# A change to a kernel

A Trainium2 kernel in raw Bass. Each change is traced through the code before it is run; then its result is given, and at the end why.

## The inputs

From the reference program:

~~~python
kernel_name = 'mk_decoder_postln_d1_seqx_r8_25d5a0'
~~~

The reference program's inputs, by name, type and shape:

~~~text
x: float32 [32, 128, 128]
ctx_1024: float32 [32, 128, 128]
L0_attn_Wq: float32 [128, 128]
L0_attn_bq: float32 [128]
L0_attn_Wk: float32 [128, 128]
L0_attn_bk: float32 [128]
L0_attn_Wv: float32 [128, 128]
L0_attn_bv: float32 [128]
L0_xattn_Wq: float32 [128, 128]
L0_xattn_Wk: float32 [128, 128]
L0_xattn_Wv: float32 [128, 128]
L0_xattn_Wo: float32 [128, 128]
L0_ffn_gate_w: float32 [8, 128]
L0_ffn_gate_b: float32 [8]
L0_ffn_w1: float32 [8, 128, 256]
L0_ffn_b1: float32 [8, 256]
L0_ffn_w2: float32 [8, 256, 128]
L0_ffn_b2: float32 [8, 128]
~~~

## The kernel

This version passes the check below. Parts that the changes do not touch are left out, as marked.

~~~python
import concourse.bass as bass
from concourse import mybir
from contextlib import ExitStack
F32 = mybir.dt.float32
BF16 = mybir.dt.bfloat16
F32R = mybir.dt.float32r
ALU = mybir.AluOpType
ACT = mybir.ActivationFunctionType
AX = mybir.AxisListType.X
P = 128
EPS = 1e-5
MASKED = -1e30
LOWEST = -3e38
def decoder_layer(nc, x, x_t, ctx_t, w_qkv, b_qkv, xwq_t, xwk_t, xwv_t, xwo_t, gate_t, gate_b, w1, b1, w2, b2, out):
    NB, S, D = x.shape
    E, _, HID = w1.shape
    GB = 2
    T = GB * S
    NG = NB // GB
    NH, DH = 16, 8
    NJ = NH // 2
    QUADS = NH // 4
    UNITS = GB * QUADS
    LAG = 2
    SCALE = float(DH) ** -0.5
    NHB = HID // P
    K_OUT = 32
    Q_PART = [0, 0, 0, 1, 1, 2]
    K_PART = [0, 1, 2, 0, 1, 0]
    TERMS = len(Q_PART)
# ... lines 31 to 35 left out
    with ExitStack() as ctx:
        def sb(name, shape, dt=F32):
            return ctx.enter_context(nc.sbuf_tensor(name, shape, dt))
        def sem(name):
            return ctx.enter_context(nc.semaphore(name))
        ident = sb("ident", [P, P])
# ... lines 42 to 45 left out
        m_tmp = sb("m_tmp", [P, 1], BF16)
# ... lines 47 to 56 left out
        xwq_s = sb("xwq_s", [P, D])
        xwk_s = sb("xwk_s", [P, D])
# ... lines 59 to 62 left out
        w1_s = sb("w1_s", [P, E, HID])
        w1_hi = sb("w1_hi", [P, E, HID], F32R)
        w1_lo = sb("w1_lo", [P, E, HID], F32R)
        b1_s = sb("b1_s", [P, E, NHB])
        w2_s = sb("w2_s", [P, E, NHB, D])
        b2_s = sb("b2_s", [P, D])
        x_s = sb("x_s", [P, GB, D])
        xT_s = sb("xT_s", [P, T])
# ... lines 71 to 76 left out
        eqT = sb("eqT", [P, T])
        gh = sb("gh", [P, GB, 2, D])
        r_s = sb("r_s", [P, GB, D])
        r1 = sb("r1", [P, GB, D])
        x1 = sb("x1", [P, 2, GB, D])
# ... lines 82 to 92 stand in the diff
        mT = sb("mT", [2 * 3 * NMR, S], BF16)
        at = sb("at", [P, 3, 4, S])
        oT = sb("oT", [P, GB, QUADS, S])
        rden = sb("rden", [P, GB, NH])
        on = sb("on", [P, GB, D])
        onT = sb("onT", [P, GB, S])
        r2 = sb("r2", [P, GB, D])
        x2 = sb("x2", [P, GB, D])
        x2T = sb("x2T", [P, T])
        x2_hi = sb("x2_hi", [P, T], F32R)
        x2_lo = sb("x2_lo", [P, T], F32R)
        lg = sb("lg", [P, GB, 2 * E])
        top = sb("top", [P, GB, 8])
        two = sb("two", [P, GB, 8])
        rep = sb("rep", [P, GB, 2 * E])
        chosen = sb("chosen", [P, GB, E])
        lsh = sb("lsh", [P, GB, E])
# ... lines 110 to 112 left out
        gmul = sb("gmul", [P, GB, E])
        gates = sb("gates", [P, GB, P])
        gT = sb("gT", [P, GB, S])
        hs = sb("hs", [P, 2, NHB, T])
        acc = sb("acc", [P, GB, D])
# ... lines 118 to 122 left out
        W = [ctx.enter_context(nc.psum_tensor(f"W{n}", [P, 512], F32)) for n in range(5)]
        HB = [ctx.enter_context(nc.psum_tensor(f"HB{n}", [P, 512], F32)) for n in range(2)]
        YB = ctx.enter_context(nc.psum_tensor("YB", [P, 512], F32))
        const_step, dve_set, consts_ready = sem("const_step"), sem("dve_set"), sem("consts_ready")
        bias_in, bias_step, bias_ready = sem("bias_in"), sem("bias_step"), sem("bias_ready")
        attn_w_in, xattn_w_in, expert_w_in = sem("attn_w_in"), sem("xattn_w_in"), sem("expert_w_in")
        w1_hi_done, w1_lo_done = sem("w1_hi_done"), sem("w1_lo_done")
# ... lines 130 to 148 stand in the diff
        veps_done = [sem(f"veps{n}_done") for n in range(3)]
        rstd_done = [sem(f"rstd{n}_done") for n in range(3)]
        def wait(eng, s, value):
            if not (isinstance(value, int) and value <= 0):
                eng.wait_ge(s, value)
        def hold(eng, s, value):
            at_least = value if isinstance(value, int) else eng.snap(eng.to_reg(value))
            eng.wait_ge(consts_ready, 1)
            eng.wait_ge(s, at_least)
        def waits(eng, *pairs):
            known = [(s, v if isinstance(v, int) else eng.snap(eng.to_reg(v))) for s, v in pairs]
            for s, v in known:
                wait(eng, s, v)
        def turn(t, par, do):
# ... lines 163 to 200 stand in the diff
                turn(t, t % 2, do)
            with eng.Fori(LOOP[0], LOOP[1] - 1, 2) as t:
                turn(t, LOOP[0] % 2, do)
# ... lines 204 to 209 left out
        def _(sp):
            def load_tokens(g):
                wait(sp, qkv_ps, g * GB)
                sp.dma_start(xT_s[:, :], x_t[:, bass.ds(g * T, T)]).then_inc(xT_in, 16)
# ... lines 214 to 220 stand in the diff
                    sp.wait_ge(mT_done, g + 1)
                    for n in range(2):
                        sp.dma_start(q_zb[M_ROW + 3 * n:M_ROW + 3 * n + 3, n, :, :, :].rearrange("p j b s -> p (j b s)"),
# ... lines 224 to 240 stand in the diff
            load_tokens(0)
            load_context(0)
            sp.dma_start(xwk_s[:, :], xwk_t).then_inc(xattn_w_in, 16)
            sp.dma_start(xwv_s[:, :], xwv_t).then_inc(xattn_w_in, 16)
            sp.dma_start(xwq_s[:, :], xwq_t).then_inc(xattn_w_in, 16)
            sp.dma_start(xwo_s[:, :], xwo_t).then_inc(xattn_w_in, 16)
            sp.wait_ge(dve_set, 3)
            sp.dma_start(gate_s[:, 0:E], gate_t).then_inc(expert_w_in, 16)
            sp.dma_start(b2_s[0:E, :], b2).then_inc(expert_w_in, 16)
            sp.dma_start(b1_s[:, :, :], b1).then_inc(expert_w_in, 16)
            sp.dma_start(w1_s[:, :, :], w1.rearrange("e d h -> d e h")).then_inc(expert_w_in, 16)
            sp.dma_start(w2_s[:, :, :, :], w2.rearrange("e (n p) o -> p e n o", p=P)).then_inc(expert_w_in, 16)
            sp.wait_ge(consts_ready, 1)
            pipeline(sp, do)
        @block.gpsimd
        def _(pool):
            pool.dma_start(bias_bc[:, :], b_qkv.rearrange("(o n) -> o n", o=1).broadcast_to([P, 3 * D])).then_inc(bias_in, 16)
# ... lines 258 to 277 left out
            pool.affine_select(out=m_tmp[:, :], in_=m_tmp[:, :], compare_op=ALU.is_ge, fill=0.0,
                               base=M_ROW + 5, pattern=[[0, 1]], channel_multiplier=-1).then_inc(const_step, 1)
            pool.affine_select(out=par_tmp[:, :], in_=par_tmp[:, :], compare_op=ALU.is_ge, fill=0.0,
                               base=DH - 1, pattern=[[PAIR, P // PAIR]], channel_multiplier=-1).then_inc(const_step, 1)
            def inverse_deviation(g, n):
                pool.wait_ge(mv_done[n], g + 1)
                pool.tensor_tensor(veps[n][:, :], mv[n][:, :, 1], eps_s[:, :], ALU.add).then_inc(veps_done[n], 1)
                pool.wait_ge(veps_done[n], g + 1)
                pool.tensor_tensor(rstd[n][:, :], veps[n][:, :], mhalf[:, :], ALU.pow).then_inc(rstd_done[n], 1)
            def do(step, g, par, *more):
# ... lines 288 to 300 stand in the diff
            pipeline(pool, do)
# ... lines 302 to 315 stand in the diff
                        if b == 0:
                            wait(act, eqT_ps, g)
                            wait(act, kv_done, GB * g)
                            wait(act, x1_done, GB * g)
                        for n in range(2):
                            act.activation(eqk[:, b, n, :], W[3 + b][:, n * D:n * D + D], ACT.Exp, bias=nmax1[:, b, n:n + 1],
                                           accum_out=sum1[:, b, n:n + 1]).then_inc(e_done, 1)
# ... lines 323 to 329 stand in the diff
                    act.wait_ge(eqT_ps, g + 1)
                    act.activation(eqT[:, :], W[0][:, 0:T], ACT.Copy).then_inc(eqT_done, 1)
                    act.wait_ge(mk_ps, g + 1)
                    act.activation(mkkv[:, :, 0, :], W[1][:, 0:T].rearrange("p (b d) -> p b d", b=GB), ACT.Copy).then_inc(mk_done, 1)
# ... lines 334 to 371 stand in the diff
            pipeline(act, do)
# ... lines 373 to 421 stand in the diff
                        mm(W[3 + b][:, 0:3 * D], ones_b[:, :], bias_m[:, :], start=False, stop=True).then_inc(qkv_ps, 1)
                elif step == "score_maxima":
                    if more[0] == 0:
# ... lines 425 to 440 stand in the diff
                    pe.wait_ge(gates_done, g + 1)
                    for b in range(GB):
                        last = nc.tensor.transpose(W[2][:, b * S:b * S + S], gates[:, b, :], ident[:, :])
                    last.then_inc(gT_ps, 1)
                    pe.wait_ge(gT_done, g + 1)
                    for b in range(GB):
                        last = mm(W[2][:, T + b * D:T + b * D + D], gT[:, b, :], b2_s[:, :], start=True, stop=True)
                    last.then_inc(b2_ps, 1)
                elif step == "landmarks":
                    pe.wait_ge(e_done, 2 * GB * (g + 1))
                    wait(pe, nm_done, UNITS * g)
                    for b in range(GB):
                        last = nc.tensor.transpose(W[0][:, b * S:b * S + S], eqk[:, b, 0, :], ident[:, :])
                    last.then_inc(eqT_ps, 1)
                    pe.wait_ge(kn_done, GB * (g + 1))
                    mm(W[1][:, 0:T], pairs[:, :], kn[:, :, :], start=True, stop=True).then_inc(mk_ps, 1)
# ... lines 457 to 461 left out
                elif step == "key_products":
                    pe.wait_ge(mk_done, g + 1)
                    pe.wait_ge(eqT_done, g + 1)
                    pe.wait_ge(kv_done, GB * (g + 1))
                    for b in range(GB):
                        last = mm(W[0][:, b * 2 * D:(b + 1) * 2 * D], kn[:, b, :], mkkv[:, b, :, :], start=True, stop=True)
                    last.then_inc(gh_ps, 1)
                elif step == "combine_products":
                    pe.wait_ge(gh_done, g + 1)
                    for b in range(GB):
                        last = mm(W[1][:, b * D:b * D + D], gh[:, b, 0, :], gh[:, b, 1, :], start=True, stop=True)
                    last.then_inc(r_ps, 1)
                elif step == "self_output":
                    pe.wait_ge(r_done, g + 1)
                    wait(pe, mT_done, g)
# ... lines 477 to 493 stand in the diff
                        if not (isinstance(g, int) and g + 1 >= NG):
# ... lines 495 to 508 stand in the diff
                            v = u - LAG
                            b, quad = v // QUADS, v % QUADS
                            pe.wait_ge(sel_done, UNITS * g + v + 1)
                            for c in range(4):
                                last = mm(W[2 + b][K_OUT * c:K_OUT * c + K_OUT, quad * S:quad * S + S],
                                          vaug[:, b, 4 * quad + c, :], at[:, v % 3, c, :], start=True, stop=True,
                                          tile_position=(0, K_OUT * c))
                            last.then_inc(av_ps, 1)
                elif step == "project_v":
                    wait(pe, exp_done, UNITS * g)
                    for b in range(GB):
# ... lines 520 to 545 stand in the diff
        def _(dve):
            fills = [(ones_b, 1.0), (gate_s, 0.0), (b2_s, 0.0), (q_dn, 0.0), (vaug, 0.0), (gates, 0.0),
                     (two, LOWEST), (lg, LOWEST), (nm_p, 0.0)]
            for tile, value in fills:
                dve.memset(tile[tuple(slice(None) for _ in tile.shape)], value).then_inc(dve_set, 1)
# ... lines 551 to 557 stand in the diff
            dve.wait_ge(bias_in, 16)
            dve.tensor_copy(bias_p[:, 0, :], bias_bc[:, :]).then_inc(bias_step, 1)
            dve.wait_ge(bias_step, 1)
            dve.tensor_tensor(bias_r[:, :], bias_bc[:, :], bias_p[:, 0, :], ALU.subtract).then_inc(bias_step, 1)
# ... lines 562 to 564 left out
            dve.tensor_tensor(bias_p[:, 2, :], bias_r[:, :], bias_p[:, 1, :], ALU.subtract).then_inc(bias_step, 1)
            dve.tensor_scalar(bias_t[:, 0, :], bias_p[:, 0, :], ident[:, 0:1], None, ALU.mult).then_inc(bias_step, 1)
            dve.wait_ge(bias_step, 5)
# ... lines 568 to 574 stand in the diff
                hold(dve, stats_done[n], g + 1)
# ... lines 576 to 596 stand in the diff
                    dve.tensor_tensor(lg[:, :, 0:E], W[2][:, 0:T].rearrange("p (b e) -> p b e", b=GB)[:, :, 0:E],
                                      gateb_s[:, :].unsqueeze(1).broadcast_to([P, GB, E]), ALU.add).then_inc(lg_done, 1)
                    hold(dve, lg_done, g + 1)
                    for b in range(GB):
                        dve.max(top[:, b, :], lg[:, b, 0:E]).then_inc(top_step, 1)
# ... lines 602 to 631 stand in the diff
                    for b in range(GB):
                        dve.wait_ge(qkv_ps, GB * g + b + 1)
                        wait(dve, e_done, 2 * GB * g)
                        dve.tensor_reduce(nmax1[:, b, :], W[3 + b][:, 0:2 * D].rearrange("p (n d) -> p n d", n=2), AX, ALU.max,
                                          negate=True).then_inc(nmax_done, 1)
                elif step == "spread_q":
                    dve.wait_ge(q_in, 16 * TERMS * (g + 1))
                    wait(dve, st_ps, UNITS * g)
# ... lines 640 to 646 stand in the diff
                                          ALU.max, negate=True).then_inc(nm_done, 1)
                elif step == "split_maxima":
                    dve.wait_ge(nm_done, UNITS * (g + 1))
                    wait(dve, mT_ps, g)
                    src = nm[:, :, :, :].rearrange("p n j b -> p n (j b)")
                    res = nm_r[:, :, :, :].rearrange("p n j b -> p n (j b)")
                    dve.tensor_copy(nm_p[:, :, 0, :], src).then_inc(nm_step, 1)
                    dve.wait_ge(nm_step, 4 * g + 1)
                    dve.tensor_tensor(res, src, nm_p[:, :, 0, :], ALU.subtract).then_inc(nm_step, 1)
# ... lines 656 to 658 left out
                    dve.tensor_tensor(nm_p[:, :, 2, :], res, nm_p[:, :, 1, :], ALU.subtract).then_inc(nm_step, 1)
                elif step == "landmarks":
                    for b in range(GB):
                        dve.wait_ge(e_done, 2 * GB * g + 2 * b + 2)
                        dve.reciprocal(rs1[:, b, :], sum1[:, b, :]).then_inc(rs1_done, 1)
                        dve.wait_ge(rs1_done, GB * g + b + 1)
                        dve.tensor_scalar(kn[:, b, :], eqk[:, b, 1, :], rs1[:, b, 1:2], None, ALU.mult).then_inc(kn_done, 1)
# ... lines 666 to 674 stand in the diff
                    for b in range(GB):
# ... lines 676 to 693 stand in the diff
                        dve.wait_ge(rden_done, GB * g + b + 1)
# ... lines 695 to 711 stand in the diff
def kernel(**inputs):
    import numpy as _np
# ... lines 714 to 719 left out
    def by_parity(w):
        return w.T.reshape(d, 8, 2, 8).transpose(0, 2, 3, 1).reshape(d, d)
    laid = {
        "x": a["x"],
        "x_t": a["x"].reshape(nb * s, d).T,
        "ctx_t": a["ctx_1024"].reshape(nb * s, d).T,
# ... lines 726 to 748 left out
~~~

## The check

Each version is built for the chip and then run in the instruction-level simulator with its race detector on. The run must end, and the outputs must be finite and agree with the reference within bounds. A version can fail by a data race, a semaphore race, a deadlock, NaN or inf, wrong values, a read of memory that it has not written, or a refusal by the build. The simulator fills memory that was never written with NaN and refuses most reads of bytes that still belong to an earlier tile.

## Change 1, to the kernel above

~~~diff
--- before.py
+++ after.py
@@ -82,11 +82,11 @@
         x1T = sb("x1T", [P, T])
         cT_s = sb("cT_s", [P, T])
         vaug = sb("vaug", [P, GB, NH, K_OUT])
-        parts = sb("parts", [P, 3, 2, T], BF16)
-        rest = sb("rest", [P, 2 * T])
+        parts = sb("parts", [P, 2, 3, T], BF16)
+        rest = sb("rest", [P, 2, T])
         q_dn = sb("q_dn", [P, NJ, GB, S], BF16)
         q_zb = sb("q_zb", [P, 2, NJ, GB, S], BF16)
-        k_dn = sb("k_dn", [P, NJ, GB, S], BF16)
+        k_dn = sb("k_dn", [P, 2, NJ, GB, S], BF16)
         nm = sb("nm", [P, 2, NJ, GB])
         nm_r = sb("nm_r", [P, 2, NJ, GB])
         nm_p = sb("nm_p", [P, 2, 3, NMR], BF16)
@@ -130,19 +130,19 @@
         x_in, xT_in, cT_in, q_in, k_in, m_in = (sem(n) for n in ("x_in", "xT_in", "cT_in", "q_in", "k_in", "m_in"))
         gateb_in_stores = sem("gateb_in_stores")
         qkv_ps, mk_ps, eqT_ps, gh_ps, r_ps, attn_ps = (sem(n) for n in ("qkv_ps", "mk_ps", "eqT_ps", "gh_ps", "r_ps", "attn_ps"))
-        x1T_ps, kp_ps, qp_ps, v_ps = (sem(n) for n in ("x1T_ps", "kp_ps", "qp_ps", "v_ps"))
+        x1T_ps, kq_ps, v_ps = (sem(n) for n in ("x1T_ps", "kq_ps", "v_ps"))
         s_ps, mT_ps, st_ps, av_ps, oo_ps, onT_ps, y_ps = (sem(n) for n in ("s_ps", "mT_ps", "st_ps", "av_ps", "oo_ps", "onT_ps", "y_ps"))
         x2T_ps, lg_ps, gT_ps, b2_ps, h_ps, ye_ps = (sem(n) for n in ("x2T_ps", "lg_ps", "gT_ps", "b2_ps", "h_ps", "ye_ps"))
         e_done, mk_done, eqT_done, r_done, x1T_done = (sem(n) for n in ("e_done", "mk_done", "eqT_done", "r_done", "x1T_done"))
         p1_done, p2_done, exp_done, oT_done, onT_done, mT_done = (sem(n) for n in ("p1_done", "p2_done", "exp_done", "oT_done", "onT_done", "mT_done"))
-        x2T_done, x2_hi_done, eg_done, gT_done, h0_done = (sem(n) for n in ("x2T_done", "x2_hi_done", "eg_done", "gT_done", "h0_done"))
+        x2T_done, x2_hi_done, eg_done, gT_done, h_done = (sem(n) for n in ("x2T_done", "x2_hi_done", "eg_done", "gT_done", "h_done"))
         nmax_done, rs1_done, kn_done, kv_done, gh_done, r1_done, x1_done = (
             sem(n) for n in ("nmax_done", "rs1_done", "kn_done", "kv_done", "gh_done", "r1_done", "x1_done"))
         vaug_done, rest_done, p3_done, q_zb_done, nm_done, nm_step = (
             sem(n) for n in ("vaug_done", "rest_done", "p3_done", "q_zb_done", "nm_done", "nm_step"))
         rden_done, on_done, r2_done, x2_done, x2_lo_done = (sem(n) for n in ("rden_done", "on_done", "r2_done", "x2_done", "x2_lo_done"))
         lg_done, top_step, sum_step, gates_done, acc0_done = (sem(n) for n in ("lg_done", "top_step", "sum_step", "gates_done", "acc0_done"))
-        h1_done, acc_done, o_done = sem("h1_done"), sem("acc_done"), sem("o_done")
+        acc_done, o_done = sem("acc_done"), sem("o_done")
         stats_done = [sem(f"stats{n}_done") for n in range(3)]
         mv_done = [sem(f"mv{n}_done") for n in range(3)]
         sel_done = sem("sel_done")
@@ -163,38 +163,70 @@
             def run(step, back, *more):
                 if not isinstance(t, int) or 0 <= t - back < NG:
                     do(step, t - back, (par + back) % 2, *more)
+            run("project", 0)
+            run("score_maxima", 1, 0)
+            run("score_maxima", 1, 1)
+            run("transpose_x2", 2)
+            run("score_maxima", 1, 2)
+            run("load_next", -1)
+            run("score_maxima", 1, 3)
             run("gate_logits", 2)
-            run("expert_start", 2)
-            run("project", 0)
-            run("spread_q", 1)
-            run("score_maxima", 1, 0, UNITS // 2)
+            run("hidden", 2, 0)
+            run("score_maxima", 1, 4)
+            run("top_two", 2)
+            run("hidden", 2, 1)
+            run("score_maxima", 1, 5)
+            run("weigh", 2)
+            run("score_maxima", 1, 6)
+            run("gates", 2)
+            run("score_maxima", 1, 7)
+            run("split_maxima", 1)
+            run("expert_out", 2, 0)
+            run("landmarks", 0)
             run("gate_bias", 2)
-            run("expert", 2, 0)
-            run("score_maxima", 1, UNITS // 2, UNITS)
-            run("split_maxima", 1)
-            run("landmarks", 0)
-            run("expert", 2, 1)
+            run("hidden", 2, 2)
             run("send_maxima", 1)
-            run("load_next", -1)
             run("key_products", 0)
-            run("expert", 2, 2)
+            run("project_k", 0)
+            run("expert_out", 2, 1)
             run("combine_products", 0)
-            run("expert", 2, 3)
+            run("hidden", 2, 3)
             run("self_output", 0)
-            run("attend", 1, 0, UNITS // 2 + 1)
-            run("expert", 2, 4)
-            run("project_q_k", 0)
-            run("attend", 1, UNITS // 2 + 1, UNITS + LAG)
-            run("expert", 2, 5)
-            run("split_q_k", 0)
-            run("stack_q_k", 0)
-            run("normalise", 1)
+            run("expert_out", 2, 2)
+            run("split_k", 0)
+            run("attend", 1, 0)
+            run("attend", 1, 1)
+            run("hidden", 2, 4)
+            run("attend", 1, 2)
+            run("expert_out", 2, 3)
+            run("norm_x1", 0)
+            run("attend", 1, 3)
+            run("hidden", 2, 5)
+            run("transpose_x1", 0)
+            run("attend", 1, 4)
+            run("expert_out", 2, 4)
+            run("project_q", 0)
+            run("attend", 1, 5)
+            run("hidden", 2, 6)
+            run("split_q", 0)
+            run("attend", 1, 6)
+            run("normalise", 1, 0)
+            run("expert_out", 2, 5)
+            run("attend", 1, 7)
+            run("transpose_on", 1, 0)
+            run("attend", 1, 8)
+            run("hidden", 2, 7)
+            run("cross_output", 1, 0)
+            run("attend", 1, 9)
+            run("expert_out", 2, 6)
+            run("normalise", 1, 1)
             run("project_v", 0)
-            run("expert", 2, 6)
-            run("cross_output", 1)
-            run("expert", 2, 7)
-            run("expert_end", 2)
-            run("transpose_x2", 1)
+            run("transpose_on", 1, 1)
+            run("expert_out", 2, 7)
+            run("cross_output", 1, 1)
+            run("norm_x2", 1)
+            run("spread_q", 0)
+            run("norm_out", 2)
         LOOP = (3, NG - 1)
         def pipeline(eng, do):
             for t in range(LOOP[0]):
@@ -214,7 +246,7 @@
                 wait(sp, r1_done, g * GB)
                 sp.dma_start(x_s[:, :, :], x[bass.ds(g * GB, GB), :, :].rearrange("b s d -> s b d")).then_inc(x_in, 16)
             def load_context(g):
-                waits(sp, (v_ps, g), (kp_ps, g))
+                waits(sp, (v_ps, g), (kq_ps, 2 * g))
                 sp.dma_start(cT_s[:, :], ctx_t[:, bass.ds(g * T, T)]).then_inc(cT_in, 16)
             def do(step, g, par, *more):
                 if step == "send_maxima":
@@ -224,17 +256,20 @@
                                      mT[3 * NMR * n:3 * NMR * (n + 1), :]).then_inc(m_in, 16)
                 elif step == "load_next" and not (isinstance(g, int) and g == 0):
                     load_tokens(g)
-                elif step == "stack_q_k":
-                    waits(sp, (q_zb_done, 2 * g), (st_ps, UNITS * g), (p1_done, g + 1))
+                elif step in ("split_k", "split_q"):
+                    q = step == "split_q"
+                    if q:
+                        waits(sp, (q_zb_done, 2 * g), (p1_done, 2 * g + 2))
+                    else:
+                        waits(sp, (st_ps, UNITS * (g - 1)), (p1_done, 2 * g + 1))
                     for part, done in ((0, None), (1, p2_done), (2, p3_done)):
                         if done:
-                            sp.wait_ge(done, g + 1)
+                            sp.wait_ge(done, 2 * g + 1 + q)
                         for n in range(TERMS):
                             rows = slice(PAIR * n, PAIR * n + PAIR)
-                            if Q_PART[n] == part:
-                                sp.dma_start(q_dn[rows, :, :, :].rearrange("d j b s -> d j (b s)"), parts[:, part, 0, :]).then_inc(q_in, 16)
-                            if K_PART[n] == part:
-                                sp.dma_start(k_dn[rows, :, :, :].rearrange("d j b s -> d j (b s)"), parts[:, part, 1, :]).then_inc(k_in, 16)
+                            if (Q_PART if q else K_PART)[n] == part:
+                                dst = q_dn[rows, :, :, :] if q else k_dn[rows, par, :, :, :]
+                                sp.dma_start(dst.rearrange("d j b s -> d j (b s)"), parts[:, q, part, :]).then_inc(q_in if q else k_in, 16)
                 elif step == "project_v" and not (isinstance(g, int) and g == NG - 1):
                     load_context(g + 1)
             sp.dma_start(wqkv_s[:, :].rearrange("p (w n) -> p w n", w=3), w_qkv.rearrange("w p n -> p w n")).then_inc(attn_w_in, 16)
@@ -288,13 +323,13 @@
                 if step == "self_output":
                     inverse_deviation(g, 0)
                 elif step == "attend":
-                    for u in range(max(more[0] - 1, 0), min(more[1] - 1, UNITS)):
+                    for u in [more[0] - 1] if 1 <= more[0] <= UNITS else []:
                         hold(pool, exp_done, UNITS * g + u + 1)
                         pool.affine_select(out=at[:, u % 3, :, :], in_=at[:, u % 3, :, :], compare_op=ALU.is_ge, fill=0.0,
                                            base=0, pattern=[[0, 4], [1, S]], channel_multiplier=-1).then_inc(sel_done, 1)
-                elif step == "cross_output":
+                elif step == "norm_x2":
                     inverse_deviation(g, 1)
-                elif step == "expert_end":
+                elif step == "norm_out":
                     inverse_deviation(g, 2)
                     hold(pool, o_done, GB * (g + 1))
                     pool.dma_start(out[bass.ds(g * GB, GB), :, :].rearrange("b s d -> s b d"), o_s[:, :, :]).then_inc(gateb_in_stores, 16)
@@ -302,14 +337,12 @@
             pool.wait_ge(gateb_in_stores, 16 * (NG + 1))
         @block.scalar
         def _(act):
-            def hidden(g, e):
-                act.wait_ge(h_ps, E * g + e + 1)
-                act.activation(hs[:, e % 2, 0, :], HB[e % 2][:, 0:T], ACT.Relu, bias=b1_s[:, e, 0:1]).then_inc(h0_done, 1)
             def do(step, g, par, *more):
-                if step == "expert_start":
-                    hidden(g, 0)
-                elif step == "expert" and more[0] < E - 1:
-                    hidden(g, more[0] + 1)
+                if step == "hidden":
+                    e = more[0]
+                    act.wait_ge(h_ps, E * g + e + 1)
+                    for n in range(NHB):
+                        act.activation(hs[:, e % 2, n, :], HB[e % 2][:, n * T:n * T + T], ACT.Relu, bias=b1_s[:, e, n:n + 1]).then_inc(h_done, 1)
                 elif step == "project":
                     for b in range(GB):
                         act.wait_ge(nmax_done, GB * g + b + 1)
@@ -323,7 +356,7 @@
                 elif step == "gate_bias":
                     act.wait_ge(gT_ps, g + 1)
                     act.activation(gT[:, :, :], W[2][:, 0:T].rearrange("p (b s) -> p b s", b=GB), ACT.Copy).then_inc(gT_done, 1)
-                elif step == "gate_logits":
+                elif step == "weigh":
                     act.wait_ge(top_step, 7 * g + 6)
                     act.activation(eg[:, :, :], lsh[:, :, :], ACT.Exp).then_inc(eg_done, 1)
                 elif step == "landmarks":
@@ -334,38 +367,43 @@
                 elif step == "send_maxima":
                     act.wait_ge(mT_ps, g + 1)
                     act.activation(mT[:, :], W[2][0:2 * 3 * NMR, 0:S // 2].bitcast(BF16), ACT.Copy).then_inc(mT_done, 1)
+                elif step == "key_products":
+                    act.wait_ge(gh_ps, g + 1)
+                    act.activation(gh[:, :, :, :], W[0][:, :].rearrange("p (b n d) -> p b n d", b=GB, n=2), ACT.Copy).then_inc(gh_done, 1)
                 elif step == "combine_products":
                     act.wait_ge(r_ps, g + 1)
                     act.activation(r_s[:, :, :], W[1][:, 0:T].rearrange("p (b d) -> p b d", b=GB), ACT.Copy).then_inc(r_done, 1)
-                elif step == "project_q_k":
+                elif step == "transpose_x1":
                     act.wait_ge(x1T_ps, g + 1)
                     act.activation(x1T[:, :], W[4][:, 0:T], ACT.Copy).then_inc(x1T_done, 1)
-                elif step == "split_q_k":
-                    act.wait_ge(kp_ps, g + 1)
-                    act.wait_ge(qp_ps, g + 1)
-                    wait(act, q_in, 16 * TERMS * g)
-                    wait(act, k_in, 16 * TERMS * g)
-                    act.activation(parts[:, 0, :, :], W[4][:, :].rearrange("p (n t) -> p n t", n=2), ACT.Copy).then_inc(p1_done, 1)
-                    act.wait_ge(rest_done, g + 1)
-                    act.activation(parts[:, 1, :, :], rest[:, :].rearrange("p (n t) -> p n t", n=2), ACT.Copy).then_inc(p2_done, 1)
+                elif step in ("split_k", "split_q"):
+                    q = step == "split_q"
+                    act.wait_ge(kq_ps, 2 * g + 1 + q)
+                    wait(act, q_in if q else k_in, 16 * TERMS * g)
+                    act.activation(parts[:, q, 0, :], W[4][:, T * q:T * q + T], ACT.Copy).then_inc(p1_done, 1)
+                    act.wait_ge(rest_done, 2 * g + 1 + q)
+                    act.activation(parts[:, q, 1, :], rest[:, q, :], ACT.Copy).then_inc(p2_done, 1)
                 elif step == "attend":
-                    for u in range(more[0], min(more[1], UNITS)):
+                    for u in more if more[0] < UNITS else []:
                         act.wait_ge(st_ps, UNITS * g + u + 1)
                         wait(act, av_ps, UNITS * g + u - 2)
                         act.activation(at[:, u % 3, :, :], W[u % 2][:, :].rearrange("p (h s) -> p h s", h=4),
                                        ACT.Exp, scale=SCALE).then_inc(exp_done, 1)
                 elif step == "normalise":
-                    for b in range(GB):
+                    for b in more:
                         act.wait_ge(av_ps, UNITS * g + QUADS * (b + 1))
                         act.activation(oT[:, b, :, :], W[2 + b][:, :].rearrange("p (c s) -> p c s", c=QUADS), ACT.Copy).then_inc(oT_done, 1)
-                elif step == "cross_output":
-                    for b in range(GB):
+                elif step == "transpose_on":
+                    for b in more:
                         act.wait_ge(onT_ps, GB * g + b + 1)
                         act.activation(onT[:, b, :], W[2 + b][:, 0:S], ACT.Copy).then_inc(onT_done, 1)
+                elif step == "project_v":
+                    act.wait_ge(v_ps, g + 1)
+                    act.activation(vaug[:, :, :, 0:DH], W[0][:, 0:T].rearrange("p (b h d) -> p b h d", b=GB, h=NH), ACT.Copy).then_inc(vaug_done, 1)
                 elif step == "transpose_x2":
                     act.wait_ge(x2T_ps, g + 1)
-                    act.activation(x2_hi[:, :], W[1][:, 0:T], ACT.Copy).then_inc(x2_hi_done, 1)
-                    act.activation(x2T[:, :], W[1][:, 0:T], ACT.Copy).then_inc(x2T_done, 1)
+                    act.activation(x2_hi[:, :], W[2][:, 0:T], ACT.Copy).then_inc(x2_hi_done, 1)
+                    act.activation(x2T[:, :], W[2][:, 0:T], ACT.Copy).then_inc(x2T_done, 1)
             act.wait_ge(consts_ready, 1)
             act.wait_ge(expert_w_in, 16 * 5)
             act.activation(w1_hi[:, :, :], w1_s[:, :, :], ACT.Copy).then_inc(w1_hi_done, 1)
@@ -373,49 +411,41 @@
         @block.tensor
         def _(pe):
             mm = nc.tensor.matmul
-            def hidden(g, e):
-                if e >= 2:
-                    pe.wait_ge(h0_done, E * g + e - 1)
-                    pe.wait_ge(h1_done, E * g + e - 1)
-                for n in range(NHB):
-                    block_n = slice(n * P, n * P + P)
-                    for w, v in ((w1_lo, x2_hi), (w1_hi, x2_lo), (w1_hi, x2_hi)):
-                        last = mm(HB[e % 2][:, n * T:n * T + T], w[:, e, block_n], v[:, :], start=(w is w1_lo), stop=(w is w1_hi and v is x2_hi))
-                last.then_inc(h_ps, 1)
-            def expert_out(g, e):
-                pe.wait_ge(h0_done, E * g + e + 1)
-                pe.wait_ge(h1_done, E * g + e + 1)
-                if e == 0:
-                    pe.wait_ge(acc0_done, g + 1)
-                else:
-                    pe.wait_ge(acc_done, GB * (E * g + e))
-                for b in range(GB):
-                    for n in range(NHB):
-                        last = mm(YB[:, b * D:b * D + D], hs[:, e % 2, n, b * S:b * S + S], w2_s[:, e, n, :],
-                                  start=(n == 0), stop=(n == NHB - 1))
-                last.then_inc(ye_ps, 1)
             def do(step, g, par, *more):
                 first = isinstance(g, int) and g == 0
                 if step == "gate_logits":
                     pe.wait_ge(x2T_done, g + 1)
+                    pe.wait_ge(x2_lo_done, g + 1)
                     for b in range(GB):
                         last = mm(W[2][:, b * P:b * P + P], x2T[:, b * S:b * S + S], gate_s[:, :], start=True, stop=True)
                     last.then_inc(lg_ps, 1)
-                elif step == "expert_start":
-                    pe.wait_ge(x2_hi_done, g + 1)
-                    pe.wait_ge(x2_lo_done, g + 1)
-                    hidden(g, 0)
-                elif step == "expert":
-                    if more[0] < E - 1:
-                        hidden(g, more[0] + 1)
-                    expert_out(g, more[0])
+                elif step == "hidden":
+                    e = more[0]
+                    if e == 0:
+                        pe.wait_ge(x2_hi_done, g + 1)
+                    if e >= 2:
+                        pe.wait_ge(h_done, NHB * (E * g + e - 1))
+                    for n in range(NHB):
+                        block_n = slice(n * P, n * P + P)
+                        for w, v in ((w1_lo, x2_hi), (w1_hi, x2_lo), (w1_hi, x2_hi)):
+                            last = mm(HB[e % 2][:, n * T:n * T + T], w[:, e, block_n], v[:, :], start=(w is w1_lo), stop=(w is w1_hi and v is x2_hi))
+                    last.then_inc(h_ps, 1)
+                elif step == "expert_out":
+                    e = more[0]
+                    pe.wait_ge(h_done, NHB * (E * g + e + 1))
+                    wait(pe, acc_done, GB * (E * g + e))
+                    for b in range(GB):
+                        for n in range(NHB):
+                            last = mm(YB[:, b * D:b * D + D], hs[:, e % 2, n, b * S:b * S + S], w2_s[:, e, n, :],
+                                      start=(n == 0), stop=(n == NHB - 1))
+                    last.then_inc(ye_ps, 1)
                 elif step == "project":
                     pe.wait_ge(xT_in, 16 * (g + 1))
                     if first:
                         pe.wait_ge(attn_w_in, 16)
                         pe.wait_ge(bias_ready, 1)
                         pe.wait_ge(consts_ready, 1)
-                    wait(pe, rest_done, g)
+                    wait(pe, rest_done, 2 * g)
                     wait(pe, r2_done, GB * (g - 1))
                     for b in range(GB):
                         mm(W[3 + b][:, 0:3 * D], xT_s[:, b * S:b * S + S], wqkv_s[:, :], start=True, stop=False)
@@ -425,16 +455,15 @@
                         pe.wait_ge(k_in, 16 * TERMS * (g + 1))
                         pe.wait_ge(q_zb_done, 2 * (g + 1))
                         pe.wait_ge(vaug_done, g + 1)
-                        wait(pe, x2T_done, g)
-                        wait(pe, x2_lo_done, g)
-                    for u in range(*more):
+                        wait(pe, exp_done, UNITS * g)
+                    for u in more:
                         b, quad = u // QUADS, u % QUADS
                         if u >= 2:
                             pe.wait_ge(nm_done, UNITS * g + u - 1)
                         mm(W[u % 2][:, :], ident_b[:, :], mask4[:, :, :], start=True, stop=False, skip_group_check=True)
                         for c in range(4):
                             h = 4 * quad + c
-                            last = mm(W[u % 2][:, c * S:c * S + S], q_zb[:, h % 2, h // 2, b, :], k_dn[:, h // 2, b, :],
+                            last = mm(W[u % 2][:, c * S:c * S + S], q_zb[:, h % 2, h // 2, b, :], k_dn[:, par, h // 2, b, :],
                                       start=False, stop=(c == 3), skip_group_check=True)
                         last.then_inc(s_ps, 1)
                 elif step == "gate_bias":
@@ -477,17 +506,21 @@
                     for b in range(GB):
                         last = mm(W[2][:, b * D:b * D + D], eqT[:, b * S:b * S + S], r_s[:, b, :], start=True, stop=True)
                     last.then_inc(attn_ps, 1)
-                elif step == "project_q_k":
+                elif step == "project_k":
+                    pe.wait_ge(cT_in, 16 * (g + 1))
+                    pe.wait_ge(kv_done, GB * (g + 1))
+                    if first:
+                        pe.wait_ge(xattn_w_in, 64)
+                    mm(W[4][:, 0:T], xwk_s[:, :], cT_s[:, :], start=True, stop=True).then_inc(kq_ps, 1)
+                elif step == "transpose_x1":
+                    pe.wait_ge(rest_done, 2 * g + 1)
                     pe.wait_ge(x1_done, GB * (g + 1))
                     for b in range(GB):
                         last = nc.tensor.transpose(W[4][:, b * S:b * S + S], x1[:, par, b, :], ident[:, :])
                     last.then_inc(x1T_ps, 1)
-                    pe.wait_ge(cT_in, 16 * (g + 1))
-                    if first:
-                        pe.wait_ge(xattn_w_in, 64)
+                elif step == "project_q":
                     pe.wait_ge(x1T_done, g + 1)
-                    mm(W[4][:, T:2 * T], xwk_s[:, :], cT_s[:, :], start=True, stop=True).then_inc(kp_ps, 1)
-                    mm(W[4][:, 0:T], xwq_s[:, :], x1T[:, :], start=True, stop=True).then_inc(qp_ps, 1)
+                    mm(W[4][:, T:2 * T], xwq_s[:, :], x1T[:, :], start=True, stop=True).then_inc(kq_ps, 1)
                 elif step == "attend":
                     if more[0] == 0:
                         pe.wait_ge(m_in, 16 * 2 * (g + 1))
@@ -495,14 +528,14 @@
                             pe.wait_ge(gh_done, g + 2)
                             pe.wait_ge(r_done, g + 2)
                             pe.wait_ge(r1_done, GB * (g + 2))
-                    for u in range(*more):
+                    for u in more:
                         if u < UNITS:
                             b, quad = u // QUADS, u % QUADS
                             if u >= 2:
                                 pe.wait_ge(exp_done, UNITS * g + u - 1)
                             for j in range(2):
                                 pair = 2 * quad + j
-                                last = mm(W[u % 2][:, j * 2 * S:(j + 1) * 2 * S], k_dn[:, pair, b, :], q_zb[:, :, pair, b, :],
+                                last = mm(W[u % 2][:, j * 2 * S:(j + 1) * 2 * S], k_dn[:, par, pair, b, :], q_zb[:, :, pair, b, :],
                                           start=True, stop=True)
                             last.then_inc(st_ps, 1)
                         if u >= LAG:
@@ -520,26 +553,26 @@
                         last = mm(W[0][:, b * D:b * D + D], cT_s[:, b * S:b * S + S], xwv_s[:, :], start=True, stop=True)
                     last.then_inc(v_ps, 1)
                 elif step == "normalise":
-                    for b in range(GB):
+                    for b in more:
                         pe.wait_ge(oT_done, GB * g + b + 1)
                         for c in range(QUADS):
                             last = nc.tensor.transpose(W[2 + b][:, c * P:c * P + P], oT[:, b, c, :], ident[:, :])
                         last.then_inc(oo_ps, 1)
-                elif step == "cross_output":
-                    for b in range(GB):
+                elif step == "transpose_on":
+                    for b in more:
                         pe.wait_ge(on_done, GB * g + b + 1)
                         nc.tensor.transpose(W[2 + b][:, 0:S], on[:, b, :], ident[:, :]).then_inc(onT_ps, 1)
-                    for b in range(GB):
+                elif step == "cross_output":
+                    for b in more:
                         pe.wait_ge(onT_done, GB * g + b + 1)
                         mm(W[2 + b][:, D:2 * D], onT[:, b, :], xwo_s[:, :], start=True, stop=True).then_inc(y_ps, 1)
                 elif step == "transpose_x2":
                     pe.wait_ge(x2_done, GB * (g + 1))
-                    pe.wait_ge(exp_done, UNITS * (g + 1))
                     if first:
                         pe.wait_ge(expert_w_in, 16 * 5)
                         pe.wait_ge(w1_lo_done, 1)
                     for b in range(GB):
-                        last = nc.tensor.transpose(W[1][:, b * S:b * S + S], x2[:, b, :], ident[:, :])
+                        last = nc.tensor.transpose(W[2][:, b * S:b * S + S], x2[:, b, :], ident[:, :])
                     last.then_inc(x2T_ps, 1)
             pipeline(pe, do)
         @block.vector
@@ -551,7 +584,7 @@
             dve.wait_ge(dve_set, N_FILLS)
             dve.memset(vaug[:, :, :, DH:DH + 1], 1.0).then_inc(dve_set, 1)
             dve.wait_ge(const_step, 17)
-            dve.tensor_copy(k_dn[:, :, :, :], m_tmp[:, 0:1].unsqueeze(2).unsqueeze(3).broadcast_to([P, NJ, GB, S])).then_inc(dve_set, 1)
+            dve.tensor_copy(k_dn[:, :, :, :, :].rearrange("p r j b s -> p (r j) b s"), m_tmp[:, 0:1].unsqueeze(2).unsqueeze(3).broadcast_to([P, 2 * NJ, GB, S])).then_inc(dve_set, 1)
             dve.reduce_sum(parity[:, 0:1], par_tmp[:, :], AX).then_inc(dve_set, 1)
             dve.wait_ge(dve_set, N_FILLS + 3)
             dve.tensor_scalar(parity[:, 1:2], parity[:, 0:1], -1.0, 1.0, ALU.mult, ALU.add).then_inc(consts_ready, 1)
@@ -568,7 +601,7 @@
             dve.scalar_tensor_tensor(bias_t[:, 1, :], bias_p[:, 1, :], ident[:, 1:2], bias_t[:, 0, :], ALU.mult, ALU.add).then_inc(bias_step, 1)
             dve.wait_ge(bias_step, 6)
             dve.scalar_tensor_tensor(bias_m[:, :], bias_p[:, 2, :], ident[:, 2:3], bias_t[:, 1, :], ALU.mult, ALU.add).then_inc(bias_ready, 1)
-            def norm(g, n, src, dst, done):
+            def moments(g, n, src):
                 for b in range(GB):
                     last = dve.bn_stats(stats[n][:, b, :], src[:, b, :])
                 last.then_inc(stats_done[n], 1)
@@ -576,21 +609,10 @@
                 for b in range(GB):
                     last = dve.bn_aggr(mv[n][:, b, :], stats[n][:, b, :])
                 last.then_inc(mv_done[n], 1)
+            def norm(g, n, src, dst, done):
                 dve.wait_ge(rstd_done[n], g + 1)
                 for b in range(GB):
                     dve.tensor_scalar(dst[:, b, :], src[:, b, :], mv[n][:, b, 0:1], rstd[n][:, b:b + 1], ALU.subtract, ALU.mult).then_inc(done, 1)
-            def hidden(g, e):
-                dve.wait_ge(h0_done, E * g + e + 1)
-                dve.tensor_scalar(hs[:, e % 2, 1, :], HB[e % 2][:, T:2 * T], b1_s[:, e, 1:2], 0.0, ALU.add, ALU.max).then_inc(h1_done, 1)
-            def gather(g, e):
-                dve.wait_ge(ye_ps, E * g + e + 1)
-                for b in range(GB):
-                    if e:
-                        dve.wait_ge(acc_done, GB * (E * g + e - 1) + b + 1)
-                    else:
-                        dve.wait_ge(acc0_done, g + 1)
-                    dve.scalar_tensor_tensor(acc[:, b, :], YB[:, b * D:b * D + D], gates[:, b, e:e + 1], acc[:, b, :],
-                                             ALU.mult, ALU.add).then_inc(acc_done, 1)
             def do(step, g, par, *more):
                 if step == "gate_logits":
                     dve.wait_ge(lg_ps, g + 1)
@@ -602,30 +624,47 @@
                     dve.wait_ge(top_step, 7 * g + 2)
                     dve.tensor_copy(two[:, :, 0:2], top[:, :, 0:2]).then_inc(top_step, 1)
                     dve.tensor_tensor(lsh[:, :, :], lg[:, :, 0:E], top[:, :, 0:1].broadcast_to([P, GB, E]), ALU.subtract).then_inc(top_step, 1)
+                elif step == "top_two":
                     hold(dve, top_step, 7 * g + 4)
                     for b in range(GB):
                         dve.match_replace(rep[:, b, :], two[:, b, :], lg[:, b, :], LOWEST).then_inc(top_step, 1)
                     dve.wait_ge(top_step, 7 * g + 6)
                     dve.tensor_tensor(chosen[:, :, :], lg[:, :, 0:E], rep[:, :, 0:E], ALU.not_equal).then_inc(top_step, 1)
+                elif step == "weigh":
                     dve.wait_ge(eg_done, g + 1)
                     dve.reduce_sum(gsum[:, :], eg[:, :, :], AX).then_inc(sum_step, 1)
                     dve.wait_ge(sum_step, 3 * g + 1)
                     dve.reciprocal(grec[:, :], gsum[:, :]).then_inc(sum_step, 1)
                     dve.wait_ge(top_step, 7 * g + 7)
                     dve.tensor_tensor(gmul[:, :, :], eg[:, :, :], chosen[:, :, :], ALU.mult).then_inc(sum_step, 1)
+                elif step == "gates":
                     dve.wait_ge(sum_step, 3 * g + 3)
                     dve.tensor_tensor(gates[:, :, 0:E], gmul[:, :, :], grec[:, :].unsqueeze(2).broadcast_to([P, GB, E]), ALU.mult).then_inc(gates_done, 1)
-                elif step == "expert_start":
-                    hidden(g, 0)
                 elif step == "gate_bias":
                     dve.wait_ge(b2_ps, g + 1)
                     dve.tensor_tensor(acc[:, :, :], W[2][:, T:2 * T].rearrange("p (b d) -> p b d", b=GB), x2[:, :, :], ALU.add).then_inc(acc0_done, 1)
-                elif step == "expert":
-                    if more[0] < E - 1:
-                        hidden(g, more[0] + 1)
-                    gather(g, more[0])
-                elif step == "expert_end":
+                elif step == "expert_out":
+                    e = more[0]
+                    dve.wait_ge(ye_ps, E * g + e + 1)
+                    for b in range(GB):
+                        if e:
+                            dve.wait_ge(acc_done, GB * (E * g + e - 1) + b + 1)
+                        else:
+                            dve.wait_ge(acc0_done, g + 1)
+                        dve.scalar_tensor_tensor(acc[:, b, :], YB[:, b * D:b * D + D], gates[:, b, e:e + 1], acc[:, b, :],
+                                                 ALU.mult, ALU.add).then_inc(acc_done, 1)
+                elif step == "norm_x1":
+                    norm(g, 0, r1, x1[:, par, :, :], x1_done)
+                elif step == "norm_x2":
+                    dve.wait_ge(r2_done, GB * (g + 1))
+                    moments(g, 1, r2)
+                    norm(g, 1, r2, x2, x2_done)
+                    if isinstance(g, int) and g == 0:
+                        dve.wait_ge(w1_hi_done, 1)
+                        dve.tensor_tensor(w1_lo[:, :, :], w1_s[:, :, :], w1_hi[:, :, :].bitcast(F32), ALU.subtract).then_inc(w1_lo_done, 1)
+                elif step == "norm_out":
                     dve.wait_ge(acc_done, GB * E * (g + 1))
+                    moments(g, 2, acc)
                     dve.wait_ge(gateb_in_stores, 16 * (g + 1))
                     norm(g, 2, acc, o_s, o_done)
                 elif step == "project":
@@ -640,7 +679,7 @@
                     for n in range(2):
                         dve.tensor_scalar(q_zb[:, n, :, :, :], q_dn[:, :, :, :], parity[:, n:n + 1], None, ALU.mult).then_inc(q_zb_done, 1)
                 elif step == "score_maxima":
-                    for u in range(*more):
+                    for u in more:
                         b, quad = u // QUADS, u % QUADS
                         dve.wait_ge(s_ps, UNITS * g + u + 1)
                         dve.tensor_reduce(nm[:, :, 2 * quad:2 * quad + 2, b], W[u % 2][:, :].rearrange("p (j r s) -> p r j s", j=2, r=2), AX,
@@ -666,9 +705,6 @@
                     for b in range(GB):
                         dve.scalar_tensor_tensor(mkkv[:, b, 1, :], eqk[:, b, 1, :], rs1[:, b, 1:2], W[3 + b][:, 2 * D:3 * D],
                                                  ALU.mult, ALU.mult).then_inc(kv_done, 1)
-                elif step == "key_products":
-                    dve.wait_ge(gh_ps, g + 1)
-                    dve.tensor_copy(gh[:, :, :, :], W[0][:, :].rearrange("p (b n d) -> p b n d", b=GB, n=2)).then_inc(gh_done, 1)
                 elif step == "self_output":
                     dve.wait_ge(x_in, 16 * (g + 1))
                     dve.wait_ge(attn_ps, g + 1)
@@ -676,18 +712,15 @@
                         dve.scalar_tensor_tensor(r1[:, b, :], W[2][:, b * D:b * D + D], rs1[:, b, 0:1], x_s[:, b, :],
                                                  ALU.mult, ALU.add).then_inc(r1_done, 1)
                     dve.wait_ge(r1_done, GB * (g + 1))
-                    norm(g, 0, r1, x1[:, par, :, :], x1_done)
-                elif step == "split_q_k":
-                    dve.wait_ge(p1_done, g + 1)
-                    dve.tensor_tensor(rest[:, :], W[4][:, :], parts[:, 0, :, :].rearrange("p n t -> p (n t)"), ALU.subtract).then_inc(rest_done, 1)
-                    dve.wait_ge(p2_done, g + 1)
-                    dve.tensor_tensor(parts[:, 2, :, :].rearrange("p n t -> p (n t)"), rest[:, :], parts[:, 1, :, :].rearrange("p n t -> p (n t)"),
-                                      ALU.subtract).then_inc(p3_done, 1)
-                elif step == "project_v":
-                    dve.wait_ge(v_ps, g + 1)
-                    dve.tensor_copy(vaug[:, :, :, 0:DH], W[0][:, 0:T].rearrange("p (b h d) -> p b h d", b=GB, h=NH)).then_inc(vaug_done, 1)
+                    moments(g, 0, r1)
+                elif step in ("split_k", "split_q"):
+                    q = step == "split_q"
+                    dve.wait_ge(p1_done, 2 * g + 1 + q)
+                    dve.tensor_tensor(rest[:, q, :], W[4][:, T * q:T * q + T], parts[:, q, 0, :], ALU.subtract).then_inc(rest_done, 1)
+                    dve.wait_ge(p2_done, 2 * g + 1 + q)
+                    dve.tensor_tensor(parts[:, q, 2, :], rest[:, q, :], parts[:, q, 1, :], ALU.subtract).then_inc(p3_done, 1)
                 elif step == "normalise":
-                    for b in range(GB):
+                    for b in more:
                         dve.wait_ge(oo_ps, GB * g + b + 1)
                         heads = W[2 + b][:, :].rearrange("p (h k) -> p h k", k=K_OUT)
                         dve.reciprocal(rden[:, b, :], heads[:, :, DH]).then_inc(rden_done, 1)
@@ -695,17 +728,12 @@
                         dve.tensor_tensor(on[:, b, :].rearrange("p (h d) -> p h d", h=NH), heads[:, :, 0:DH],
                                           rden[:, b, :].unsqueeze(2).broadcast_to([P, NH, DH]), ALU.mult).then_inc(on_done, 1)
                 elif step == "cross_output":
-                    for b in range(GB):
+                    for b in more:
                         dve.wait_ge(y_ps, GB * g + b + 1)
                         dve.tensor_tensor(r2[:, b, :], W[2 + b][:, D:2 * D], x1[:, par, b, :], ALU.add).then_inc(r2_done, 1)
-                    dve.wait_ge(r2_done, GB * (g + 1))
-                    norm(g, 1, r2, x2, x2_done)
-                    if isinstance(g, int) and g == 0:
-                        dve.wait_ge(w1_hi_done, 1)
-                        dve.tensor_tensor(w1_lo[:, :, :], w1_s[:, :, :], w1_hi[:, :, :].bitcast(F32), ALU.subtract).then_inc(w1_lo_done, 1)
                 elif step == "transpose_x2":
                     dve.wait_ge(x2T_done, g + 1)
-                    dve.tensor_tensor(x2_lo[:, :], W[1][:, 0:T], x2_hi[:, :].bitcast(F32), ALU.subtract).then_inc(x2_lo_done, 1)
+                    dve.tensor_tensor(x2_lo[:, :], W[2][:, 0:T], x2_hi[:, :].bitcast(F32), ALU.subtract).then_inc(x2_lo_done, 1)
             dve.wait_ge(gateb_in_stores, 16)
             pipeline(dve, do)
 _ORDER = ["x", "x_t", "ctx_t", "w_qkv", "b_qkv", "xwq_t", "xwk_t", "xwv_t", "xwo_t", "gate_t", "gate_b", "w1", "b1", "w2", "b2"]
~~~

### Trace

1. Hunks in order.
- Buffers: `parts` becomes [P,2,3,T], `rest` [P,2,T], and `k_dn` gains a ring of two indexed by `par`.
- Semaphores: `kp_ps`/`qp_ps` merge into `kq_ps`, and `h0_done`/`h1_done` into `h_done`.
- `turn`: a new step order with single-unit `score_maxima`, `attend`, `hidden` and `expert_out`.
- SP: context wait on `kq_ps`; `split_k`/`split_q` DMAs.
- Pool: one select per `attend`; deviation steps renamed.
- ACT: both `hidden` halves, the `gh` copy, the `vaug` copy, the split parts, and x2 from W[2].
- PE: `hidden`, `expert_out`, `project_k`, `transpose_x1`, `project_q`, per-batch tails, x2 transposed into W[2].
- DVE: `k_dn` fill; `norm` split into `moments` and `norm`; gating split into four steps; `expert_out`; `norm_x1`, `norm_x2`, `norm_out`.

2. Space. `k_dn` grows by NJ·GB·S·2 = 8·2·128·2 = 4096 bytes per partition. `parts` and `rest` keep their element counts. The full total cannot be formed from the printed lines, and the growth is small.

3. W[4], turn t, group g = t. `project_k` writes W[4][:, 0:T] after `pe.wait_ge(kv_done, GB * (g + 1))`. Do the readers of the earlier qkv bank finish first? The `kv_done` instruction reads W[3 + b] last and follows `e_done` through DVE's wait, so ACT's exps are finished too. `split_k` on ACT waits for `kq_ps` 2g+1. DVE's `rest` waits for `p1_done` 2g+1. `transpose_x1` waits for `rest_done` 2g+1 before overwriting. `project_q` waits for `x1T_done`. The next `project` waits for `rest_done` 2g, where its own g is one higher. Each pair of users of the bank is ordered.

4. `k_dn` ring. Does the DMA for group g overwrite slot g%2 while group g-2 still uses it? `waits(sp, (st_ps, UNITS * (g - 1)), ...)` requires all UNITS of groups 0 to g-2. For g=0 the value is -8 and is skipped by `wait`. For g=2 it is 8, so group 0 has finished. The mask rows of both slots come from the widened fill, which precedes `consts_ready` through `dve.wait_ge(dve_set, N_FILLS + 3)`.

5. `parts`. ACT overwrites `parts[:, q, 0, :]` after `q_in` or `k_in` reaches 16·TERMS·g, that is, all six DMAs of each earlier group. With the full increments waited for, the ring reads have landed. Counters: `p1_done` gets k then q, so 2g+1 then 2g+2, matching 2g+1+q.

6. W[0] and W[1]. `project_v` writes W[0] after `exp_done` UNITS·g, with g = t, so every exp of group t-1 is done. `score_maxima` for group t-1 in turn t waits for `vaug_done` g+1 (W[0] read by ACT) and `exp_done` UNITS·g for older groups. `landmarks` waits for `e_done` and `nm_done` UNITS·g, the latter covering the last score reads. These banks are guarded.

7. W[2] for x2. `transpose_x2` waits for `x2_done`, which follows `r2_done`, the last reader of W[2] from the cross output. `gate_logits` now waits for both `x2T_done` and `x2_lo_done` before overwriting W[2], and ACT's `x2_hi` copy precedes the `x2T` copy on the same queue. The lines sending the maxima through W[2] are left out (457 to 461), so no verdict rests on them.

8. `hidden`. `h_done` counts NHB = 2 per expert. PE for e=2 waits for 2(E·g+1), so expert 0 of g is done. ACT rewrites `hs[:, 0]` for e=2 after `h_ps` 3. In turn order `expert_out` 0 precedes `hidden` 2 on PE, and PE matmuls complete in program order, so `h_ps` 3 implies that the read of hs is finished. It holds.

9. Gating on DVE. The order is `gate_logits`, `top_two`, `weigh`, `gates`. `weigh` waits for `eg_done`; ACT's `weigh` waits for `top_step` 7g+6. DVE issues increments 5 and 6 in `top_two`, before its own `weigh`. Nothing circular arises here.

10. `expert_out` against `gate_bias`. The new `turn` has:
`run("split_maxima", 1)`, `run("expert_out", 2, 0)`, `run("landmarks", 0)`, `run("gate_bias", 2)`.
Formerly `run("gate_bias", 2)` came before `run("expert", 2, 0)`. Who raises the semaphore that expert 0's accumulation needs? DVE's `expert_out` for e=0 executes `dve.wait_ge(acc0_done, g + 1)`. The printed increment of `acc0_done` is DVE's own `gate_bias` line, `dve.tensor_tensor(acc[:, :, :], W[2][:, T:2 * T]..., x2[:, :, :], ALU.add).then_inc(acc0_done, 1)`.

11. Run it by hand. At t=0 and t=1, `run` drops back=2 steps because t-2 < 0. At t=2, g=0: DVE passes `split_maxima` for group 1, then enters `expert_out` (0, 0). It waits for `ye_ps` 1. PE's `expert_out` needs `h_done` 2, and `wait(pe, acc_done, 0)` is skipped, so `ye_ps` does reach 1. DVE then waits for `acc0_done` >= 1. The value is 0: the add that increments it is queued on DVE after `landmarks` of group 2, behind this wait. DVE's stream is in order, so the add never issues.

12. Could another engine release it? ACT's and PE's `gate_bias` branches only increment `gT_ps`, `gT_done` and `b2_ps`. None touches `acc0_done`, and a semaphore with this meaning has no second writer in the printed code. PE goes on to `landmarks` of group 2 and then waits on `kn_done`, also from the stopped DVE. Everything stalls.

13. Anything earlier? The per-batch tail for group 0 in turn 1: `normalise` b=0 follows av units 0 to 3, issued by `attend` 5 (v=3), and ACT waits for `av_ps` 4. For b=1, `attend` 9 issues v=7 before `normalise` 1. `transpose_on` 0 waits for `on_done` 1, and `cross_output` 0 for `onT_done` 1. No stop or unordered pair shows up. Pool's `attend` selects unit more[0]-1 in time for v = u-2. Deviation: `moments` precedes Pool's `inverse_deviation` for each of the three norms; `norm_x1` comes later than `self_output`. All proceed.

14. Weighing. The printed accesses before turn 2 look ordered, and the operands are legal: no PSUM operand on Pool, fp32 writes to PSUM. Indexing with the Boolean `q` is a small builder unknown. The self-wait on `acc0_done` is met on every schedule at turn 2, group 0. The forecast is a hang with DVE waiting for an increment queued behind its own wait.

Verdict before the run: it deadlocks (chance of passing: 3 in 100).

### Result

The version deadlocked.

~~~text
DeadlockException: Deadlock detected!
simulate(): machine quiescent with 53 timeline(s) still parked — deadlock:
  core 0 I-124: parked on SemWait { wait: SyncWait { sync_type: semaphore, id: 161, ant_name: Some("r1_done"), wait_mode: sem_ge_imm, wait_value: Some(6), wait_reg: None }, receive_overhead_ns: 0 }
  core 0 I-1651: parked on SemWait { wait: SyncWait { sync_type: semaphore, id: 158, ant_name: Some("kn_done"), wait_mode: sem_ge_imm, wait_value: Some(6), wait_reg: None }, receive_overhead_ns: 29 }
  core 0 I-3451: parked on SemWait { wait: SyncWait { sync_type: semaphore, id: 178, ant_name: Some("acc0_done"), wait_mode: sem_ge_imm, wait_value: Some(1), wait_reg: None }, receive_overhead_ns: 7 }
[cut]
~~~

## Trying a fix

Steps 10 to 12 found it: `acc0_done` at 1 is DVE's wait for group 0, `kn_done` at 6 PE's `landmarks`, `r1_done` at 6 likely SP's token load; the rest is cut. `gate_bias` must precede `expert_out` 0; before `split_maxima`, its W[2] read also precedes the maxima.

~~~diff
--- before.py
+++ after.py
@@ -181,8 +181,8 @@
             run("gates", 2)
             run("score_maxima", 1, 7)
+            run("gate_bias", 2)
             run("split_maxima", 1)
             run("expert_out", 2, 0)
             run("landmarks", 0)
-            run("gate_bias", 2)
             run("hidden", 2, 2)
             run("send_maxima", 1)
~~~

DVE now issues the add that raises `acc0_done` before it waits for it. The add needs `b2_ps`, which needs only `gates_done` and ACT's `gT_done`, all from earlier steps or the same one, so no new cycle forms. No count or space changes. The expert order around `hs`, `HB` and `YB` stays. The remaining risk is a second fault that the stop at turn 2 hid, or a conflict in a left-out line. Chance of passing: 88 in 100.

The patched version passed the check.

The pass confirms that `gate_bias` ahead of `expert_out` 0 ends the stop, and no second fault showed; the patched version was not run on a chip. The patch cures the fault and adds no wait. It gives up only the later place of `gate_bias`, behind `landmarks`. The clause about the maxima rests on PE's left-out lines 457 to 461, a guess. Moving `expert_out` 0 behind `gate_bias` would also put the add first.

## Why change 1 failed

One engine cannot wait for an increment that it issues later in its own stream. The rule comes from the code and the message. Before the change the older `turn` kept it: `run("gate_bias", 2)` stood ahead of `run("expert", 2, 0)`, so the add preceded its waiter on DVE. The Trainium skill's page on PSUM calls VectorE's queue strict FIFO, so a chip would hang too (not run).

The trace in hindsight. The trace reached the real cause; steps 10 to 12 decided it, and they hold. Step 7 named lines 457 to 461 as left out and rested nothing on them. The failing version built and ran, which settles step 14's doubt about indexing with the Boolean `q`. The patched version's pass supports the bank, ring and counter closings of steps 3 to 9 and 13 in the simulator. It settles nothing about the chip.

To carry over. When the steps of a software-pipelined schedule are reordered, check on each in-order engine, for every semaphore that the same engine both waits on and raises, that each of its own increments that the wait needs still comes before the wait in its stream. A wait whose count is met by increments of earlier turns may stand ahead of the raising step. Follow waits on other engines' semaphores in the same way, since a cycle can also run through a second engine.
